# A change to a kernel

A Trainium2 kernel in Tile. Each change is traced through the code before it is run; then its result is given, and at the end why.

## The inputs

The reference program's inputs, by name, type and shape:

~~~text
x: float32 [2, 1024, 256]
cond_1024: float32 [2, 256]
L0_cond_Wx: float32 [256, 1024]
L0_cond_Wh: float32 [256, 1024]
L0_cond_b: float32 [1024]
L1_cond_W_router: float32 [8, 512]
L1_cond_router_bias: float32 [8]
L1_cond_s_w1: float32 [2, 512, 256]
L1_cond_s_w3: float32 [2, 512, 256]
L1_cond_s_w2: float32 [2, 256, 512]
L1_cond_r_w1: float32 [8, 256, 256]
L1_cond_r_w2: float32 [8, 256, 256]
~~~

## The kernel

This version passes the check below.

~~~python
from collections import deque
from contextlib import ExitStack
import concourse.bass as bass
import concourse.tile as tile
from concourse import mybir
from concourse.masks import make_identity
from concourse._compat import with_exitstack
F32 = mybir.dt.float32
BF16 = mybir.dt.bfloat16
AF = mybir.ActivationFunctionType
ALU = mybir.AluOpType
AX = mybir.AxisListType
PSUM = bass.MemoryType.PSUM
P = 128
N = 2
T = 1024
D = 256
K = D // P
Q = 4
ROWS = P // Q
PAIR = ROWS // 2
TH = PAIR // N
TB = 2 * TH
XB = 128
LOAD = 4
E = 8
HR = 256
NS = 2
HS = 512
TOP_K = 2
GROUPS = [128] * 7 + [64] * 2
PACES = [128] * 6 + [84, 60, 0]
FILL_BANKS = 2
ROOM = 2
ASIDE = 0.18
WARM = 5
OUT_SCALE = 1.0 / (NS + TOP_K)
RSQRT2 = 0.7071067811865476
BLOCKS = [
    (0, 0, 0), (0, 0, 1), (0, 1, 0), (1, 0, 0), (1, 0, 1), (0, 1, 1), (1, 1, 0), (1, 1, 1)
]
class Fill:
    def __init__(self):
        self.pe, self.act, self.dve = deque(), deque(), deque()
        self.aside = deque()
        self.last = False
        self.step = 0
        self.banks = FILL_BANKS
    def add(self, queue, cost, fn, lag):
        queue.append((self.step + lag, cost, fn))
    def to_act(self, cost, fn, lag=0):
        self.add(self.act, cost, fn, lag)
    def to_dve(self, cost, fn, lag=1, late=False):
        self.dve.append((self.step + lag, cost, fn, late))
    def run_dve(self, budget):
        while True:
            ready, cost, fn, late = self.dve[0] if self.dve else (0, 0.0, None, True)
            if fn and ready <= self.step and cost <= budget and not (late and self.aside):
                self.dve.popleft()
            elif self.aside and budget >= ASIDE:
                cost, fn = ASIDE, self.aside.popleft()
            else:
                return
            budget -= cost
            fn()
    def run(self, queue, budget):
        while queue and queue[0][0] <= self.step and queue[0][1] <= budget:
            _, cost, fn = queue.popleft()
            budget -= cost
            fn()
    def run_pe(self, count):
        done = 0
        while done < count and self.pe and self.pe[0][0] <= self.banks:
            opens, fn = self.pe.popleft()
            self.banks -= opens
            fn()
            done += 1
        return done
    def let_go(self):
        self.banks += 1
@with_exitstack
def lstm_moe_kernel(
    ctx: ExitStack,
    tc: tile.TileContext,
    xT: bass.AP,
    condT: bass.AP,
    wx: bass.AP,
    wh: bass.AP,
    b: bass.AP,
    wrT: bass.AP,
    rbias: bass.AP,
    s_w1T: bass.AP,
    s_w3T: bass.AP,
    s_w2T: bass.AP,
    r_w1T: bass.AP,
    r_w2T: bass.AP,
    out: bass.AP,
):
    nc = tc.nc
    const = ctx.enter_context(tc.tile_pool(name="const", bufs=1))
    wx_sb = const.tile([P, K, 4 * D], F32, name="wx_sb")
    wh_sb = const.tile([P, K, 4 * D], F32, name="wh_sb")
    cond_sb = const.tile([P, K, N], F32, name="cond_sb")
    xT_sb = const.tile([P, K, T, N], F32, name="xT_sb")
    b_sb = const.tile([P, 4 * D // P], F32, name="b_sb")
    xT_v = xT.rearrange("(k p) t n -> p k t n", p=P)
    def load_x(t0, t1):
        for k in range(K):
            nc.sync.dma_start(out=xT_sb[:, k, t0:t1, :], in_=xT_v[:, k, t0:t1, :])
    for k in range(K):
        nc.scalar.dma_start(out=wx_sb[:, k, :], in_=wx[k * P : (k + 1) * P, :])
    load_x(0, TB)
    nc.sync.dma_start(out=b_sb, in_=b)
    nc.sync.dma_start(out=cond_sb, in_=condT.rearrange("(k p) n -> p k n", p=P))
    for k in range(K):
        nc.sync.dma_start(out=wh_sb[:, k, :], in_=wh[k * P : (k + 1) * P, :])
    load_x(TB, XB)
    wr_sb = const.tile([P, 2 * K, E], F32, name="wr_sb")
    rb_sb = const.tile([P, E], F32, name="rb_sb")
    w1_sb = const.tile([P, K, NS * HS], F32, name="w1_sb")
    w3_sb = const.tile([P, K, NS * HS], F32, name="w3_sb")
    w2_sb = const.tile([P, NS * HS // P, D], F32, name="w2_sb")
    r1_sb = const.tile([P, K, E * HR], F32, name="r1_sb")
    r2_sb = const.tile([P, E * HR // P, D], F32, name="r2_sb")
    rest = deque()
    def later(dst, src):
        rest.append((dst, src))
    def load_next():
        dst, src = rest.popleft()
        at = dst[0:1]
        while len(at.shape) > 2:
            at = at[:, 0]
        nc.vector.memset(at[:, 0:1], 0.0)
        nc.sync.dma_start(out=dst, in_=src)
    later(wr_sb, wrT.rearrange("(k p) e -> p k e", p=P))
    for k in range(K):
        later(xT_sb[:, k, XB : 2 * XB, :], xT_v[:, k, XB : 2 * XB, :])
    later(rb_sb, rbias.to_broadcast([P, E]))
    for k in range(K):
        later(w1_sb[:, k, :], s_w1T[k * P : (k + 1) * P, :])
        later(w3_sb[:, k, :], s_w3T[k * P : (k + 1) * P, :])
    for k in range(K):
        for c in (slice(0, HR * E // 2), slice(HR * E // 2, HR * E)):
            later(r1_sb[:, k, c], r_w1T[k * P : (k + 1) * P, c])
    w2_v = s_w2T.rearrange("(c p) d -> p c d", p=P)
    r2_v = r_w2T.rearrange("(c p) d -> p c d", p=P)
    for c in (slice(0, 4), slice(4, 8)):
        later(w2_sb[:, c, :], w2_v[:, c, :])
    for c in (slice(0, 4), slice(4, 8), slice(8, 12), slice(12, 16)):
        later(r2_sb[:, c, :], r2_v[:, c, :])
    for t0 in range(2 * XB, T, 2 * XB):
        for k in range(K):
            cols = slice(t0, min(T, t0 + 2 * XB))
            later(xT_sb[:, k, cols, :], xT_v[:, k, cols, :])
    SHARED = OUT_SCALE / NS
    ident = const.tile([P, P], F32, name="ident")
    make_identity(nc, ident)
    zero = const.tile([P, TB, K, N], F32, name="zero")
    nc.vector.memset(zero, 0.0)
    ident_s = const.tile([P, P], F32, name="ident_s")
    nc.vector.tensor_scalar(ident_s, ident, 1.0 / SHARED, None, ALU.mult)
    rev = const.tile([P, E], F32, name="rev")
    nc.gpsimd.iota(
        rev,
        pattern=[[-1, E]],
        base=E,
        channel_multiplier=0,
        allow_small_or_imprecise_dtypes=True,
    )
    x2T = const.tile([P, K, T, N], F32, name="x2T")
    gates_ps = ctx.enter_context(tc.tile_pool(name="gates_ps", bufs=2, space=PSUM))
    fill_ps = ctx.enter_context(tc.tile_pool(name="fill_ps", bufs=FILL_BANKS, space=PSUM))
    cells_ps = ctx.enter_context(tc.tile_pool(name="cells_ps", bufs=1, space=PSUM))
    stepp = ctx.enter_context(tc.tile_pool(name="step", bufs=3))
    inputs = ctx.enter_context(tc.tile_pool(name="inputs", bufs=2))
    stepsp = ctx.enter_context(tc.tile_pool(name="steps", bufs=2))
    hidden = ctx.enter_context(tc.tile_pool(name="hidden", bufs=1))
    work = ctx.enter_context(tc.tile_pool(name="work", bufs=3))
    route = ctx.enter_context(tc.tile_pool(name="route", bufs=2))
    fill = Fill()
    def bank():
        if fill.last:
            pool, name = behind[0]
            behind.rotate(-1)
        else:
            pool, name = fill_ps, "ps_f"
        return pool.tile([P, 2, 256], F32, name=name)
    behind = deque([(gates_ps, "ps0"), (fill_ps, "ps_f"), (gates_ps, "ps1")])
    cond_lg = const.tile([P, E], F32, name="cond_lg")
    x2 = x2T.rearrange("p k t n -> p k (t n)")
    out_tn = out.rearrange("n t d -> t n d")
    def condition_scores(lg, k):
        nc.tensor.matmul(
            lg, cond_b[:, k].rearrange("p s n -> p (s n)"), wr_sb[:, K + k, :],
            start=(k == 0), stop=(k == K - 1), skip_group_check=True,
        )
        if k == K - 1:
            fill.to_dve(0.25, lambda: keep_scores(lg))
    def keep_scores(lg):
        nc.vector.tensor_copy(cond_lg, lg)
        fill.let_go()
    def experts(t0, S):
        W = N * S
        NT = W // P
        mov = [x2[:, k, N * t0 : N * t0 + W] for k in range(K)]
        st = {}
        piece = 0.4 if W > P else 0.25
        def lhs(k, i):
            return toks(mov[k], i)
        def toks(a, i):
            return a[:, i * P : (i + 1) * P]
        def scores(i):
            if i == 0:
                st["lg"] = bank()[:, :, :E]
            for k in range(K):
                nc.tensor.matmul(
                    st["lg"][:, i, :], lhs(k, i), wr_sb[:, k, :],
                    start=(k == 0), stop=(k == K - 1),
                )
            if i == NT - 1:
                fill.to_dve(0.2, add_condition)
        def big(name):
            return route.tile([P, NT, E], F32, name=name)
        def small(name):
            return route.tile([P, NT], F32, name=name)
        def wide(a):
            return a.unsqueeze(2).to_broadcast([P, NT, E])
        def add_condition():
            st["z"] = big("z")
            nc.vector.tensor_add(
                st["z"], st["lg"][:, :NT, :], cond_lg.unsqueeze(1).to_broadcast([P, NT, E])
            )
            fill.let_go()
            fill.to_act(0.25, squash, lag=1)
        def squash():
            st["s"] = big("s")
            nc.scalar.activation(st["s"], st["z"], AF.Sigmoid)
            fill.aside.extend(choose())
        def choose():
            s = st["s"]
            rev_w = rev.unsqueeze(1).to_broadcast([P, NT, E])
            ops = []
            sel0 = big("sel")
            ops.append(lambda: nc.vector.tensor_tensor(
                sel0, s, rb_sb.unsqueeze(1).to_broadcast([P, NT, E]), ALU.add))
            sel = sel0
            hots = []
            for j in range(TOP_K):
                m, eq, pos = small(f"m{j}"), big(f"eq{j}"), big(f"pos{j}")
                first, hot = small(f"first{j}"), big(f"hot{j}")
                ops.append(lambda m=m, sel=sel: nc.vector.tensor_reduce(m, sel, AX.X, ALU.max))
                ops.append(lambda eq=eq, sel=sel, m=m: nc.vector.tensor_tensor(
                    eq, sel, wide(m), ALU.is_equal))
                ops.append(lambda pos=pos, eq=eq: nc.vector.tensor_tensor(pos, eq, rev_w, ALU.mult))
                ops.append(lambda first=first, pos=pos: nc.vector.tensor_reduce(
                    first, pos, AX.X, ALU.max))
                ops.append(lambda hot=hot, pos=pos, first=first: nc.vector.tensor_tensor(
                    hot, pos, wide(first), ALU.is_equal))
                hots.append(hot)
                if j + 1 < TOP_K:
                    left = big(f"left{j}")
                    ops.append(lambda left=left, hot=hot, sel=sel: nc.vector.scalar_tensor_tensor(
                        left, hot, -3.0e38, sel, ALU.mult, ALU.add))
                    sel = left
            hot, picked = big("hot"), big("picked")
            den, ok, den_e, rec = small("den"), small("ok"), small("den_e"), small("rec")
            rec_ok, even = small("rec_ok"), small("even")
            scaled, evened, gate = big("scaled"), big("evened"), big("gate")
            st["gate"] = gate
            g = OUT_SCALE / 2
            ops += [
                lambda: nc.vector.tensor_add(hot, hots[0], hots[1]),
                lambda: nc.vector.tensor_mul(picked, hot, s),
                lambda: nc.vector.tensor_reduce(den, picked, AX.X, ALU.add),
                lambda: nc.vector.tensor_scalar(ok, den, 1e-9, None, ALU.is_gt),
                lambda: nc.vector.tensor_scalar(den_e, den, 1e-9, None, ALU.add),
                lambda: nc.vector.reciprocal(rec, den_e),
                lambda: nc.vector.scalar_tensor_tensor(rec_ok, rec, g, ok, ALU.mult, ALU.mult),
                lambda: nc.vector.tensor_scalar(
                    even, ok, -g / TOP_K, g / TOP_K, ALU.mult, ALU.add),
                lambda: nc.vector.tensor_tensor(scaled, picked, wide(rec_ok), ALU.mult),
                lambda: nc.vector.tensor_tensor(evened, hot, wide(even), ALU.mult),
                lambda: nc.vector.tensor_add(gate, scaled, evened),
            ]
            return ops
        def up_product(ps, half, w, c, k):
            rows = ROWS if fill.last and W <= P else P
            for r in range(0, P, rows):
                nc.tensor.matmul(
                    ps[r : r + rows, half, :W], w[:, k, c * P + r : c * P + r + rows], mov[k],
                    start=(k == 0), stop=(k == K - 1), skip_group_check=True,
                )
        def shared_up(c, i):
            if i == 0:
                if c == 0:
                    st["h_s"] = hidden.tile([P, NS * HS // P, N * P], F32, name="h_s")
                st["up"] = bank()
            up_product(st["up"], i // K, w3_sb if i // K else w1_sb, c, i % K)
            if i == 2 * K - 1:
                ps = st["up"]
                fill.to_act(0.4, lambda: shared_act(c, ps))
        def shared_act(c, ps):
            sg = work.tile([P, N * P], F32, name="sg")
            nc.scalar.activation(sg[:, :W], ps[:, 0, :W], AF.Sigmoid)
            y = work.tile([P, N * P], F32, name="y")
            fill.to_dve(piece, lambda: nc.vector.tensor_mul(y[:, :W], ps[:, 0, :W], sg[:, :W]))
            fill.to_dve(piece, lambda: shared_gate(c, ps, y))
        def shared_gate(c, ps, y):
            nc.vector.tensor_mul(st["h_s"][:, c, :W], ps[:, 1, :W], y[:, :W])
            fill.let_go()
        def routed_up(c2, i):
            if i == 0:
                if c2 == 0:
                    st["h_r"] = hidden.tile([P, E * HR // P, N * P], F32, name="h_r")
                st["up"] = bank()
            up_product(st["up"], i // K, r1_sb, 2 * c2 + i // K, i % K)
            if i == 2 * K - 1:
                ps = st["up"]
                fill.to_act(0.65, lambda: routed_act(c2, ps))
        def routed_act(c2, ps):
            er = work.tile([P, 2, N * P], F32, name="er")
            nc.scalar.activation(er[:, :, :W], ps[:, :, :W], AF.Erf, scale=RSQRT2)
            for half in range(2):
                fill.to_dve(piece, lambda half=half: routed_gate(c2, half, ps, er))
        def routed_gate(c2, half, ps, er):
            nc.vector.scalar_tensor_tensor(
                st["h_r"][:, 2 * c2 + half, :W], er[:, half, :W], 1.0, ps[:, half, :W],
                ALU.add, ALU.mult,
            )
            if half:
                fill.let_go()
        def shared_down(i, c):
            if c < 0:
                st["down"] = bank()
                x_kqj = st["down"][:, 0, :].rearrange("p (q k j) -> p k q j", q=Q, k=K)
                for k in range(K):
                    nc.tensor.matmul(
                        x_kqj[:, k], lhs(k, i), ident_s,
                        start=(k == 0), stop=False, skip_group_check=True,
                    )
                return
            last = c == NS * HS // P - 1
            nc.tensor.matmul(
                st["down"][:, 0, :], toks(st["h_s"][:, c, :], i), w2_sb[:, c, :],
                start=False, stop=last, skip_group_check=True,
            )
            if last:
                ps = st["down"]
                fill.to_dve(0.45, lambda: begin_sum(i, ps))
        def begin_sum(i, ps):
            st["acc", i] = work.tile([P, D], F32, name="acc")
            nc.vector.tensor_scalar(st["acc", i], ps[:, 0, :], SHARED, None, ALU.mult)
            fill.let_go()
        def routed_down(i, e2, j):
            if j == 0:
                st["down"] = bank()
            ps, half, h = st["down"], j // (HR // P), j % (HR // P)
            c = (2 * e2 + half) * (HR // P) + h
            nc.tensor.matmul(
                ps[:, half, :], toks(st["h_r"][:, c, :], i), r2_sb[:, c, :],
                start=(h == 0), stop=(h == HR // P - 1), skip_group_check=True,
            )
            if j == 2 * (HR // P) - 1:
                for half in range(2):
                    fill.to_dve(0.5, lambda half=half: add_expert(i, 2 * e2 + half, ps[:, half, :]), late=True)
        def add_expert(i, e, ps):
            acc = st["acc", i]
            nc.vector.scalar_tensor_tensor(
                acc, ps, st["gate"][:, i, e : e + 1], acc, ALU.mult, ALU.add
            )
            if e % 2:
                fill.let_go()
            if e == E - 1:
                t = t0 + i * (P // N)
                nc.sync.dma_start(out=out_tn[t : t + P // N], in_=acc)
        units = [(int(i == 0), lambda i=i: scores(i)) for i in range(NT)]
        for c in range(NS * HS // P):
            units += [(int(i == 0), lambda c=c, i=i: shared_up(c, i)) for i in range(2 * K)]
        for c2 in range(E * HR // P // 2):
            units += [(int(i == 0), lambda c2=c2, i=i: routed_up(c2, i)) for i in range(2 * K)]
        for i in range(NT):
            units += [
                (int(c < 0), lambda i=i, c=c: shared_down(i, c))
                for c in range(-1, NS * HS // P)
            ]
            for e2 in range(E // 2):
                units += [
                    (int(j == 0), lambda i=i, e2=e2, j=j: routed_down(i, e2, j))
                    for j in range(2 * (HR // P))
                ]
        fill.pe.extend(units)
    EDGE = ROWS - N
    hs = []
    for i in range(2):
        flat = const.tile([P, K, TB * ROWS + ROWS], F32, name=f"h{i}")
        nc.gpsimd.memset(flat, 0.0)
        hs.append(flat)
    def h_cols(t):
        at = EDGE + t % TB * ROWS
        return hs[t // TB % 2][:, :, at : at + N]
    def h_window(t, k, pair):
        at = EDGE + t % TB * ROWS - N * (t % TH) - pair * PAIR
        return hs[t // TB % 2][:, k, at : at + ROWS]
    x = xT_sb.rearrange("p k t n -> p k (t n)")
    blocks = {}
    made = set()
    def pairs(blk):
        flat = blocks[blk].rearrange("p (h c) w -> p h (c w)", c=2)
        return flat.rearrange("p h (g c r) -> p h g c r", c=2, r=PAIR)
    def keep_inputs(blk, tile_, w0, w1, ps):
        h, c = divmod(tile_, 2)
        nc.scalar.activation(
            pairs(blk)[:, h, w0 // PAIR : w1 // PAIR, c, :],
            ps[:, : w1 - w0].rearrange("p (g r) -> p g r", r=PAIR),
            AF.Identity, bias=b_sb[:, tile_ : tile_ + 1],
        )
        made.update((blk, tile_, w) for w in range(w0, w1, PAIR))
    def input_product(blk, tile_, k, w0, w1, ps):
        rows = P if w1 - w0 > P else ROWS
        for r in range(0, P, rows):
            nc.tensor.matmul(
                ps[r : r + rows, : w1 - w0],
                wx_sb[:, k, tile_ * P + r : tile_ * P + r + rows],
                x[:, k, blk * N * XB + w0 : blk * N * XB + w1],
                start=(k == 0), stop=(k == K - 1), skip_group_check=True,
            )
    def queue_inputs(blk, w0=0):
        if w0 == 0:
            blocks[blk] = inputs.tile([P, 2 * Q, N * XB], F32, name="inputs")
        st = {}
        def unit(i, j):
            if j == 0:
                st["ps"] = bank()
            ps = st["ps"]
            input_product(blk, 2 * i + j // K, j % K, w0, N * XB, ps[:, j // K])
            if j == 2 * K - 1:
                fill.to_act(0.5, lambda: keep_inputs(blk, 2 * i, w0, N * XB, ps[:, 0]))
                fill.to_act(0.5, lambda: last(2 * i + 1, ps))
        def last(tile_, ps):
            keep_inputs(blk, tile_, w0, N * XB, ps[:, 1])
            fill.let_go()
        fill.pe.extend(
            (int(j == 0), lambda i=i, j=j: unit(i, j)) for i in range(Q) for j in range(2 * K)
        )
    def inject(ps, m, grp):
        blk, g = divmod(grp, XB // TH)
        assert all((blk, 4 * m + i, g * PAIR) in made for i in range(4))
        for q in range(Q):
            nc.tensor.matmul(
                ps[q * ROWS : (q + 1) * ROWS],
                pairs(blk)[:, 2 * m + q // 2, g].rearrange("p c r -> p (c r)"),
                ident[:, q % 2 * 64 : q % 2 * 64 + 64],
                start=True, stop=False, skip_group_check=True,
            )
    def gates_tile(m):
        a = gates_ps.tile([P, 4, P], F32, name=f"ps{m}")
        return a[:, 0, :64], a[:, 1, :64], a[:, 2:]
    def residual(grp, u0, u1):
        t0 = grp * TB - 1
        nc.vector.tensor_add(
            x2T[:, :, t0 + u0 : t0 + u1, :],
            xT_sb[:, :, t0 + u0 : t0 + u1, :],
            hs[grp % 2][:, :, EDGE : EDGE + TB * ROWS].rearrange(
                "p k (u r) -> p k u r", r=ROWS
            )[:, :, u0:u1, :N],
        )
    ends, e0 = {}, 0
    for S, pace in zip(GROUPS, PACES):
        ends[e0 + S - 1] = (e0, S, pace)
        e0 += S
    assert e0 == T
    def results():
        flat = stepsp.tile([P, TB, K, 8 * N], F32, name="results")
        sgm = flat[:, :, :, : 6 * N].rearrange("p u m (a n z) -> p u m a n z", n=N, z=2)
        gf = flat[:, :, :, 6 * N :].rearrange("p u m (n z) -> p u m n z", z=2)
        for m in range(K):
            nc.scalar.activation(sgm[:, :, m, 0, :, 0], zero[:, :, m], AF.Copy)
        return sgm, gf
    nc.scalar.activation(stepp.tile([P, N], F32, name="seen0"), zero[:, 0, 0], AF.Sigmoid)
    nxt_results = results()
    cells = [cells_ps.tile([P, 3, N, 2], F32, name=f"c{m}") for m in range(K)]
    c_prev = [cells[m][:, 1] for m in range(K)]
    for m in range(K):
        nc.vector.memset(cells[m], 0.0)
    nc.vector.tensor_copy(h_cols(0), cond_sb)
    cond_b = const.tile([P, K, P // N, N], F32, name="cond_b")
    nc.vector.tensor_copy(cond_b, cond_sb.unsqueeze(2).to_broadcast([P, K, P // N, N]))
    nxt = [gates_tile(m) for m in range(K)]
    busy = nxt[0][2]
    for i in range(WARM):
        nc.tensor.matmul(
            busy, ident, ident.unsqueeze(1).to_broadcast([P, 2, P]),
            start=(i == 0), stop=False, skip_group_check=True,
        )
    blocks[0] = inputs.tile([P, 2 * Q, N * XB], F32, name="inputs")
    for i in range(Q):
        first = bank()
        for j in range(2 * K):
            input_product(0, 2 * i + j // K, j % K, 0, ROWS, first[:, j // K])
        for j in range(2):
            keep_inputs(0, 2 * i + j, 0, ROWS, first[:, j])
    for m in range(K):
        inject(nxt[m][0], m, 0)
    due = 0
    for t in range(T):
        fill.step = t
        grp, u = divmod(t, TB)
        if t % TH == 0:
            cur, nxt = nxt, [gates_tile(m) for m in range(K)]
            ps, turned, busy = [a[0] for a in cur], [a[1] for a in cur], nxt[0][2]
            fresh = True
        if u == 0:
            sgm, gf = nxt_results
        if t == 1:
            queue_inputs(0, ROWS)
        if t == XB // 2:
            queue_inputs(1)
        for k, m, pair in BLOCKS:
            for q in range(Q):
                w0 = q * D + m * P + pair * 64
                nc.tensor.matmul(
                    ps[m][q * ROWS : (q + 1) * ROWS],
                    h_window(t, k, pair),
                    wh_sb[:, k, w0 : w0 + 64],
                    start=False,
                    stop=(t % TH == TH - 1 and k == K - 1 and pair == 1),
                    skip_group_check=True,
                )
        ahead = t + 1 < T and t % TH == TH - 1
        if ahead:
            for m in range(K):
                inject(nxt[m][0], m, (t + 1) // TH)
            fresh = False
        left = max(1, due - t)
        done = fill.run_pe(min(ROOM - ahead, -(-len(fill.pe) // left)))
        for _ in range((ROOM if t < XB else 1) - done - ahead):
            nc.tensor.matmul(
                busy, ident, ident.unsqueeze(1).to_broadcast([P, 2, P]),
                start=fresh, stop=False, skip_group_check=True,
            )
            fresh = False
        rows = slice(N * (t % TH), N * (t % TH + 1))
        gates = [turned[m].rearrange("p (a r) -> p a r", r=PAIR)[:, :, rows] for m in range(K)]
        c_new = [cells[m][:, t % 2] for m in range(K)]
        seen = [stepp.tile([P, N], F32, name=f"seen{m}") for m in range(K)]
        def transpose(m):
            nc.vector.transpose(turned[m], ps[m])
        def squash(m):
            nc.scalar.activation(sgm[:, u, m, :, :, 1], gates[m][:, 0:3], AF.Sigmoid)
            nc.scalar.activation(gf[:, u, m, :, 0], gates[m][:, 3], AF.Tanh)
        def forget(m):
            nc.vector.tensor_mul(gf[:, u, m, :, 1], sgm[:, u, m, 2, :, 1], c_prev[m][:, :, 1])
        def cell(m):
            nc.vector.tensor_copy(seen[m], gf[:, u, m, :, 0])
            nc.vector.tensor_tensor_scan(
                c_new[m].rearrange("p n z -> p (n z)"),
                sgm[:, u, m, 0].rearrange("p n z -> p (n z)"),
                gf[:, u, m].rearrange("p n z -> p (n z)"),
                0.0, ALU.mult, ALU.add,
            )
        def squash_cell(m):
            nc.scalar.activation(cells[m][:, 2, :, 0], c_new[m][:, :, 1], AF.Tanh)
        def output(m):
            nc.vector.tensor_mul(h_cols(t + 1)[:, m], sgm[:, u, m, 1, :, 1], cells[m][:, 2, :, 0])
        for fn in (transpose, squash):
            for m in range(K):
                fn(m)
        for m in range(K):
            forget(m)
            cell(m)
            squash_cell(m)
        for m in range(K):
            output(m)
        if u == TB // 2 and t + TB < T:
            nxt_results = results()
        else:
            fill.run(fill.act, 1.0)
        c_prev = c_new
        if rest and t % LOAD == 0:
            load_next()
        if t == 2 * TB:
            lg = bank()[:, 0, :E]
            fill.banks -= 1
            fill.pe.extend((0, lambda k=k: condition_scores(lg, k)) for k in range(K))
        if u < TB - 1:
            fill.run_dve(0.5)
            continue
        residual(grp, int(grp == 0 or t - TB in ends), TB)
        if t in ends:
            residual(grp + 1, 0, 1)
            if t == T - 1:
                drain(fill)
                fill.last = True
                fill.banks += 4
            t0, S, pace = ends[t]
            if (t + 1) % XB == 0 and t + 1 + XB < T:
                queue_inputs((t + 1) // XB + 1)
            experts(t0, S)
            due = t + pace
    drain(fill)
def drain(fill):
    while fill.pe or fill.act or fill.dve or fill.aside:
        fill.step += 1
        fill.run_pe(4)
        fill.run(fill.act, 100.0)
        fill.run_dve(1.2)
def kernel(
    x,
    cond_1024,
    L0_cond_Wx,
    L0_cond_Wh,
    L0_cond_b,
    L1_cond_W_router,
    L1_cond_router_bias,
    L1_cond_s_w1,
    L1_cond_s_w3,
    L1_cond_s_w2,
    L1_cond_r_w1,
    L1_cond_r_w2,
):
    import numpy as np
    import concourse.bacc as bacc
    from concourse.bass_utils import run_bass_kernel_spmd
    def units(w):
        w = np.asarray(w)
        return w.reshape(Q, K, ROWS, -1).swapaxes(0, 1).reshape(w.shape)
    def gates(w):
        w = np.asarray(w)
        return w.reshape(-1, 4, Q, K, ROWS).transpose(0, 2, 3, 1, 4).reshape(w.shape)
    def inputs(w):
        w = np.asarray(w)
        w6 = w.reshape(-1, 2, 2, 2, 2, K, ROWS)
        return w6.transpose(0, 5, 3, 1, 4, 2, 6).reshape(w.shape)
    def up(w):
        return units(np.asarray(w).transpose(2, 0, 1).reshape(D, -1))
    def down(w):
        return np.asarray(w).transpose(0, 2, 1).reshape(-1, D)
    wr = np.asarray(L1_cond_W_router).T
    ins = {
        "xT": units(np.asarray(x).transpose(2, 1, 0)),
        "condT": units(np.asarray(cond_1024).T),
        "wx": inputs(units(L0_cond_Wx)),
        "wh": gates(units(L0_cond_Wh)),
        "b": inputs(np.asarray(L0_cond_b).reshape(1, -1)).reshape(-1, P).T,
        "wrT": np.concatenate([units(wr[:D]), units(wr[D:])]),
        "rbias": np.asarray(L1_cond_router_bias).reshape(1, -1),
        "s_w1T": up(L1_cond_s_w1),
        "s_w3T": up(L1_cond_s_w3),
        "s_w2T": down(L1_cond_s_w2),
        "r_w1T": up(L1_cond_r_w1),
        "r_w2T": down(L1_cond_r_w2),
    }
    nc = bacc.Bacc("TRN2", target_bir_lowering=False, num_devices=1)
    arrays, args = {}, []
    for name, a in ins.items():
        a = np.ascontiguousarray(a)
        arrays[f"in_{name}_dram"] = a
        args.append(
            nc.dram_tensor(
                f"in_{name}_dram", a.shape, mybir.dt.from_np(a.dtype), kind="ExternalInput"
            ).ap()
        )
    args.append(nc.dram_tensor("out_dram", (N, T, D), F32, kind="ExternalOutput").ap())
    with tile.TileContext(nc) as tc:
        with tc.manual_schedule():
            lstm_moe_kernel(tc, *args)
    r = run_bass_kernel_spmd(nc, [arrays], core_ids=[0])
    return r.results[0]["out_dram"]
~~~

## The check

Each version is built for the chip and then run in the instruction-level simulator with its race detector on. The run must end, and the outputs must be finite and agree with the reference within bounds. A version can fail by a data race, a semaphore race, a deadlock, NaN or inf, wrong values, a read of memory that it has not written, or a refusal by the build. The simulator fills memory that was never written with NaN and refuses most reads of bytes that still belong to an earlier tile. Tile gives a tile its slot at its first write; tiles of one tag take their slots in the order in which the code first writes them, while other ready work may be reordered; a deadlock over slots is found when the kernel is built. The race detector takes semaphore waits and drains, with what follows from them, as order. Queue order serves between TensorE's matmuls and transposes, except in the row-tile case below; on another engine it does not order a compute instruction's write after an earlier compute instruction's read, whatever the distance. It also counts as data races, when nothing orders them, two engines on one PSUM bank and 32-partition quadrant, reads included; two matmuls from different row tiles of one tiling mode into one bank and quadrant; and two Pool instructions in which different Q7 cores both read or both write the same 16 partitions, the cores being counted from each operand's start partition. A wait on an engine's compute instruction covers its earlier compute instructions. Most reads of SBUF or PSUM bytes last written under another tensor's name are refused, padding included.

## Change 1, to the kernel above

~~~diff
--- before.py
+++ after.py
@@ -442,16 +442,16 @@
         fill.pe.extend(
             (int(j == 0), lambda i=i, j=j: unit(i, j)) for i in range(Q) for j in range(2 * K)
         )
-    def inject(ps, m, grp):
+    def inject(banks, grp, i):
+        m, q = divmod(i, Q)
         blk, g = divmod(grp, XB // TH)
-        assert all((blk, 4 * m + i, g * PAIR) in made for i in range(4))
-        for q in range(Q):
-            nc.tensor.matmul(
-                ps[q * ROWS : (q + 1) * ROWS],
-                pairs(blk)[:, 2 * m + q // 2, g].rearrange("p c r -> p (c r)"),
-                ident[:, q % 2 * 64 : q % 2 * 64 + 64],
-                start=True, stop=False, skip_group_check=True,
-            )
+        assert all((blk, 4 * m + 2 * (q // 2) + c, g * PAIR) in made for c in range(2))
+        nc.tensor.matmul(
+            banks[m][0][q * ROWS : (q + 1) * ROWS],
+            pairs(blk)[:, 2 * m + q // 2, g].rearrange("p c r -> p (c r)"),
+            ident[:, q % 2 * 64 : q % 2 * 64 + 64],
+            start=True, stop=False, skip_group_check=True,
+        )
     def gates_tile(m):
         a = gates_ps.tile([P, 4, P], F32, name=f"ps{m}")
         return a[:, 0, :64], a[:, 1, :64], a[:, 2:]
@@ -499,8 +499,8 @@
             input_product(0, 2 * i + j // K, j % K, 0, ROWS, first[:, j // K])
         for j in range(2):
             keep_inputs(0, 2 * i + j, 0, ROWS, first[:, j])
-    for m in range(K):
-        inject(nxt[m][0], m, 0)
+    for i in range(K * Q):
+        inject(nxt, 0, i)
     due = 0
     for t in range(T):
         fill.step = t
@@ -508,7 +508,6 @@
         if t % TH == 0:
             cur, nxt = nxt, [gates_tile(m) for m in range(K)]
             ps, turned, busy = [a[0] for a in cur], [a[1] for a in cur], nxt[0][2]
-            fresh = True
         if u == 0:
             sgm, gf = nxt_results
         if t == 1:
@@ -526,19 +525,15 @@
                     stop=(t % TH == TH - 1 and k == K - 1 and pair == 1),
                     skip_group_check=True,
                 )
-        ahead = t + 1 < T and t % TH == TH - 1
-        if ahead:
-            for m in range(K):
-                inject(nxt[m][0], m, (t + 1) // TH)
-            fresh = False
         left = max(1, due - t)
-        done = fill.run_pe(min(ROOM - ahead, -(-len(fill.pe) // left)))
-        for _ in range((ROOM if t < XB else 1) - done - ahead):
+        done = fill.run_pe(min(ROOM, -(-len(fill.pe) // left)))
+        if not done:
             nc.tensor.matmul(
                 busy, ident, ident.unsqueeze(1).to_broadcast([P, 2, P]),
-                start=fresh, stop=False, skip_group_check=True,
-            )
-            fresh = False
+                start=(t == 0), stop=False, skip_group_check=True,
+            )
+        if t // TH + 1 < T // TH:
+            inject(nxt, t // TH + 1, t % TH)
         rows = slice(N * (t % TH), N * (t % TH + 1))
         gates = [turned[m].rearrange("p (a r) -> p a r", r=PAIR)[:, :, rows] for m in range(K)]
         c_new = [cells[m][:, t % 2] for m in range(K)]
~~~

### Trace

1. The diff, in order.
- `inject(banks, grp, i)`: one matmul per call, with `m, q = divmod(i, Q)`. It writes 32 partitions by 64 columns of bank `ps{m}`, and the assert is narrowed to two input tiles.
- Prologue: eight calls, i = 0..7, fill group 0.
- `fresh = True` at `t % TH == 0` is removed.
- The `ahead` block is removed. `run_pe` may take `min(ROOM, ...)` units at every step. One busy matmul runs only if `not done`, with `start=(t == 0)`. Then `inject(nxt, t // TH + 1, t % TH)` runs at every step while a next group exists.

2. Index coverage. K*Q = 8 = TH, so t % 8 = 0..3 gives m=0, q=0..3, and 4..7 gives m=1, q=0..3. Every quadrant of both banks is injected once per group. The guard is `t // 8 + 1 < 128`: t=1015 injects group 127 with i=7, and t=1016..1023 inject nothing. Coverage is complete.

3. Are the inputs ready, now that the first injection comes seven steps earlier?
- At t=0, group 1 reads block 0, g=1, w=16. The prologue makes w=0 and 16 for all eight tiles.
- At t=8, group 2 needs w=32. `queue_inputs(0, ROWS)` at t=1 adds 16 units, and `left` is 1, so two run per step. Tiles 0,1 finish on PE at t=2, 2,3 at t=4, 4,5 at t=6 and 6,7 at t=8.
- `keep_inputs` follows in the same step, at costs 0.5+0.5. At t=8, `results()` replaces the act run, so tiles 6,7 are made at t=9. The first inject that needs them is i=6 at t=14. The assert holds.
- Block 1 is queued at t=64 and first read at t=120. Block 2 is queued at t=127, ahead of the expert units, and first read at t=248. Block 7 is queued at t=767 and first read at t=888. All are ready well before use.

4. Does the `inputs` tag with 2 buffers still free in time? Block 2 takes block 0's slot, whose last inject is now at t=119, earlier than before. No cycle over slots arises.

5. Can an inject's `start=True` clear partial sums of another group? The PSUM page of the Trainium skill says a first matmul clears bits over the whole bank in the quadrants it writes. Injects for nxt go to the other slot of each tag, not to `cur`. Within nxt, each inject touches only its own quadrant q. Bits of busy columns 256..511 in that quadrant are cleared, which merely turns the next busy write there into an overwrite. Earlier quadrants keep their injected bits.

6. Can the busy matmul clear injected bits? It has `start=True` only at t=0, where `fill.pe` is empty and done=0. It comes before the first inject. Later busy matmuls have start=False and cover only columns 256..511. The gate values at columns 0..63 are safe, so the recurrent sums stay right.

7. Engine order and banks. Inject and busy are both full 128-row TensorE matmuls, so no two row tiles meet. DVE and ACT touch `turned` in the cur bank, not in nxt. The first write to a reused slot comes after t=7's reads of `turned` through the slot release, and the t=8 gate products already need h from t=7. No bank conflict is found.

8. What do the start=False busy matmuls land on when nxt is a newly allocated tile? The old code set `fresh` at each new tile, so its first busy write cleared the bits. Following tag `ps0`, slots A and B:
- Tile 0 (A): warm-up writes 256..511, then the prologue injects clear all four quadrants. Those columns end with bits clear.
- Tile 1 (B): busy runs at t=0, and injects at t=0..3 clear the quadrants. Units occupy t=1..8, so no busy follows. Bits end clear at 256..511.
- Tile 2 (A): no busy at t=8 (done=2), then busy at t=9..15. Injects at t=8..11 clear quadrants 0..3, but busy at t=12..15 writes 256..511 again. Bits end set in all four quadrants.
- Tile 3 (B): busy at t=16 meets clear bits and overwrites. It is harmless there.
- Tile 4 (A): at t=24 the queue is empty (condition scores come at t=32), so done=0 and busy is issued before any inject of this tile, with start=False.

9. Are the bits on A really still set at t=24? Between t=15 and t=24 tile 2 is `cur`: it receives gate matmuls with start=False on columns 0..63 and DVE transposes into `turned`. The PSUM page of the Trainium skill says vector writes leave the bits alone and a first matmul clears them. Nothing clears columns 256..511. The busy matmul at t=24 therefore adds to values written under tile 2's name, in memory now belonging to tile 4.

10. Is that a read that counts? Where a bit is set, the result is old data plus product, so the old content is an operand. The check refuses a read of bytes still belonging to an earlier tile, and its simulator follows the written-bits. No engine reads `busy` afterwards, and the values are small integers, so nothing wrong or infinite reaches an output. Only the ownership rule is at stake. Whether the simulator counts accumulation as such a read is not printed, and that is the remaining doubt.

11. Remaining places. The final nxt `ps1` tile is never written, which creates no access. In the drain, `bank()` tiles on the gate tags open with start=True on each quadrant. New operands have the same shapes as the old inject. No space grows.

12. Weighing. Inputs, indices, recurrent sums and orders all close. The first open defect is the busy matmul that opens tile 4 at t=24 on set bits left by tile 2. It occurs on every schedule, since it follows from program order on TensorE. The forecast is a refusal for reading an earlier tile's data. If accumulation is not counted as a read, the version would pass, because those columns never feed a result.

Verdict before the run: it reads memory that it has not written, or goes out of bounds (chance of passing: 42 in 100).

### Result

The version read memory that it had not written, or went out of bounds.

~~~text
RuntimeError: Attempt to read data for psum tensor ps0_1520 (id: 19) accessed memory that's potentially conflicting with
  - ps0_669 (line 456, id: 15)
~~~

## Trying a fix

Steps 8 to 10 found it. `ps0_1520` (id 19) is the tile the start=False busy matmul reads, likely tile 4; `ps0_669` (line 456, id 15) owned its slot before, likely tile 2. A first busy after some injects would also read stale quadrants, so every tile needs an opener before `inject`.

~~~diff
--- before.py
+++ after.py
@@ -528,8 +528,8 @@
         left = max(1, due - t)
         done = fill.run_pe(min(ROOM, -(-len(fill.pe) // left)))
-        if not done:
+        if t % TH == 0 or not done:
             nc.tensor.matmul(
                 busy, ident, ident.unsqueeze(1).to_broadcast([P, 2, P]),
-                start=(t == 0), stop=False, skip_group_check=True,
+                start=(t % TH == 0), stop=False, skip_group_check=True,
             )
         if t // TH + 1 < T // TH:
~~~

At each t % 8 == 0 the busy matmul now overwrites columns 256..511 in all four quadrants before the first inject. Later busy matmuls add only to their own tile or overwrite where an inject cleared bits. Injected gates keep their bits. The cost is at most 128 busy matmuls at group starts, with no space or new engine pairing. The remaining risk is an untested fault later in the changed unit pacing. Chance of passing: 88 in 100.

The patched version passed the check.

The run confirms that the patched version passes; it was not run on a chip. The patch cures the fault and gives up a little of the change: at t % 8 == 0 a busy matmul now runs beside fill units too. The condition `t % TH == 0 or` was not tested alone. "every tile needs an opener" is too wide: `ps1` tiles take no busy matmul. No other place needs mending.

## Why change 1 failed

By the PSUM page of the Trainium skill, a matmul without `start=True` adds wherever the written-bit is still set, so the old content is an operand. The check counts that as a read. Before the change, `fresh = True` at each new tile made its first busy matmul clear the bits, unless the injects had already cleared all four quadrants.

On a chip the add raises no error, by the same page, and nothing reads those columns: only the checker objects.

The trace in hindsight. The forecast was right. Steps 8 and 9 decided it, and their recount holds: 16 input units run two per step over t=1..8, tile 3 opens on clear bits at t=16, and the queue is empty at t=24. One clause of step 4 is false: block 0's last inject is not earlier than before, since the old code also made it (for group 15) at t=119; the step's conclusion about the slot stands. Step 10 left open whether an accumulation counts as a read of an earlier tile's bytes; the message settles that it does. The closing of the inputs, the assert and the injected columns in steps 2 to 7 is supported by the pass of the patched version, which keeps those lines apart from the busy matmul's condition and its start.

To carry over. When a change moves or drops the `start=True` of matmuls into a PSUM tile that reuses a slot, find, on every path and in each quadrant of each new tile, the matmuls that come before the first `start=True` there, and check whether the previous tile left written-bits set on their columns, even if those columns are never read.
